# A change to a kernel

A Trainium2 kernel in Tile. Each change is traced through the code before it is run; then its result is given, and at the end why.

## The inputs

From the reference program:

~~~python
kernel_name = 'mk_adj_resnorm_d2_adj_64_6da680'
def setup_inputs(seed: int = 0):
    np.random.seed(seed)
    _w = jnp.asarray
    def _rec_inputs():
        import jax
        import jax.numpy as jnp
        _gk = jax.random.key(seed)
        x = -9.806e-05 + 1 * jax.random.normal(jax.random.fold_in(_gk, 1), (4096, 64), jnp.float32)
        _a = jax.random.bernoulli(jax.random.fold_in(_gk, 2), 0.00390625, (4096, 4096))
        _af = _a.astype(jnp.float32)
        adj = _af
        return x, adj
    x, adj = _rec_inputs()
    def _L0_gnn_setup():
        import jax, jax.numpy as jnp
        import numpy as np
        N, D_IN, D_OUT = (8192, 64, 64)
        MAX_NEIGH = 100
        DECAY = 0.5
        key = jax.random.key(seed)
        k1, k2, k3, k4 = jax.random.split(key, 4)
        stdv = 1.0 / np.sqrt(D_OUT)
        inputs = {'input': jax.random.normal(k1, (N, D_IN), dtype=jnp.float32), 'adj': jax.random.randint(k2, (N, N), 0, 2).astype(jnp.float32), 'weight': jax.random.uniform(k3, (D_IN, D_OUT), minval=-stdv, maxval=stdv, dtype=jnp.float32), 'bias': jax.random.uniform(k4, (D_OUT,), minval=-stdv, maxval=stdv, dtype=jnp.float32)}
        return inputs
    _L0_gnn_all = _L0_gnn_setup()
    _L0_gnn_in = {k: v for k, v in _L0_gnn_all.items() if k in ('weight', 'bias', )}
    del _L0_gnn_all
    def _L1_gnn_setup():
        import jax, jax.numpy as jnp
        import numpy as np
        N, D_IN, D_OUT = (16384, 64, 64)
        AVG_DEG = 32.0
        L2_EPS = 1e-12
        key = jax.random.key(seed)
        kx, ka, kw, kb = jax.random.split(key, 4)
        X = jax.random.normal(kx, (N, D_IN), dtype=jnp.float32)
        adj = (jax.random.uniform(ka, (N, N)) < AVG_DEG / N).astype(jnp.float32)
        bound = 1.0 / np.sqrt(2 * D_IN)
        W = jax.random.uniform(kw, (2 * D_IN, D_OUT), dtype=jnp.float32, minval=-bound, maxval=bound)
        b = jax.random.uniform(kb, (D_OUT,), dtype=jnp.float32, minval=-bound, maxval=bound)
        return {'X': X, 'adj': adj, 'W': W, 'b': b}
    _L1_gnn_all = _L1_gnn_setup()
    _L1_gnn_in = {k: v for k, v in _L1_gnn_all.items() if k in ('W', 'b', )}
    del _L1_gnn_all
    return {
        "x": x,
        "adj": adj,
        "L0_gnn_weight": _L0_gnn_in["weight"],
        "L0_gnn_bias": _L0_gnn_in["bias"],
        "L1_gnn_W": _L1_gnn_in["W"],
        "L1_gnn_b": _L1_gnn_in["b"],
    }
~~~

## The kernel

This version passes the check below.

~~~python
from collections import defaultdict
from contextlib import ExitStack
import concourse.bass as bass
import concourse.tile as tile
from concourse import mybir
from concourse.bass import ts
from concourse._compat import with_exitstack
F32 = mybir.dt.float32
BF16 = mybir.dt.bfloat16
FP16 = mybir.dt.float16
F8 = mybir.dt.float8e4
I16 = mybir.dt.int16
I32 = mybir.dt.int32
AF = mybir.ActivationFunctionType
ALU = mybir.AluOpType
AX = mybir.AxisListType
PE = mybir.EngineType.PE
ACT = mybir.EngineType.Activation
DVE = mybir.EngineType.DVE
POOL = mybir.EngineType.Pool
SP = mybir.EngineType.SP
P = 128
R = 512
TB = R // P
KB = 4
H = P // 2
MAX_NEIGH = 100
STEP = 128.0
W_EXP = 127 - MAX_NEIGH
LO = 2048.0
LN_EPS = 1e-5
L2_EPS = 1e-12
QUOTA = 4
KEPT = 4
@with_exitstack
def adj_resnorm_kernel(
    ctx: ExitStack,
    tc: tile.TileContext,
    x: bass.AP,
    x_pairs: bass.AP,
    adjT: bass.AP,
    w0: bass.AP,
    b0: bass.AP,
    w1: bass.AP,
    b1: bass.AP,
    out: bass.AP,
):
    nc = tc.nc
    D = w0.shape[0]
    NG, NK = adjT.shape[0], adjT.shape[1]
    NB = NK * KB
    NH = 2 * NB
    NS = NG * NK
    PSUM = bass.MemoryType.PSUM
    const = ctx.enter_context(tc.tile_pool(name="const", bufs=1))
    a16p = ctx.enter_context(tc.tile_pool(name="a16", bufs=23))
    a8p = ctx.enter_context(tc.tile_pool(name="a8", bufs=KEPT * (NK - KEPT)))
    wp = ctx.enter_context(tc.tile_pool(name="wp", bufs=2))
    epi = ctx.enter_context(tc.tile_pool(name="epi", bufs=2))
    one = ctx.enter_context(tc.tile_pool(name="one", bufs=3))
    small = ctx.enter_context(tc.tile_pool(name="small", bufs=2))
    ps_v = ctx.enter_context(tc.tile_pool(name="ps_v", bufs=2, space=PSUM))
    ps_a = ctx.enter_context(tc.tile_pool(name="ps_a", bufs=1, space=PSUM))
    ps_m = ctx.enter_context(tc.tile_pool(name="ps_m", bufs=2, space=PSUM))
    ctx.enter_context(tc.manual_schedule(engines={PE, ACT, DVE, POOL, SP}))
    chunks = []
    for g in range(NG):
        n = 1 if g == 0 else 2 if g < 4 else 4
        chunks += [[(g, k) for k in range(k0, k0 - n, -1)] for k0 in range(NK - 1, -1, -n)]
    steps = [s for c in chunks for s in c]
    when = {s: i for i, s in enumerate(steps)}
    A = [[None] * NK for _ in range(NG)]
    loads = iter(steps)
    def load_next(n=1, pieces=1):
        for _ in range(n):
            s = next(loads, None)
            if s is None:
                return
            g, k = s
            a = a16p.tile([P, KB, R], BF16, tag="a16", name=f"a16_{g}_{k}")
            for h in range(pieces):
                qs = slice(h * KB // pieces, (h + 1) * KB // pieces)
                nc.gpsimd.dma_start(out=a[:, qs, :], in_=adjT[g, k][:, qs, :])
            A[g][k] = a
    x1 = const.tile([P, NB, D], F32, name="x1")
    xhl = const.tile([P, NB, 2 * D], FP16, name="xhl")
    x1hl = const.tile([P, NB, 2 * D], FP16, name="x1hl")
    c1 = const.tile([P, NB, D], F32, name="c1")
    xp = c1
    def load_xp(k):
        nc.gpsimd.dma_start(out=xp[:, ts(k, KB), :], in_=x_pairs[:, ts(k, KB), :])
    def load_x(g):
        nc.gpsimd.dma_start(out=x1[:, ts(g, TB), :], in_=x[:, ts(g, TB), :])
    load_next(1, pieces=2)
    dist = epi.tile([P, P], I32, tag="hT", name="dist")
    nc.gpsimd.iota(dist, [[1, P]], base=0, channel_multiplier=-1)
    load_next()
    of_p = epi.tile([P, P], I32, tag="y", name="of_p")
    nc.gpsimd.iota(of_p, [[2, KB], [2 * KB, 16], [1, 2]], base=0, channel_multiplier=-1)
    of_m = epi.tile([P, P], I32, tag="z", name="of_m")
    nc.gpsimd.iota(of_m, [[4, 2], [1, 2], [2 * KB, 16], [2, 2]], base=0, channel_multiplier=-1)
    load_xp(NK - 1)
    for k in range(NK - 2, 2, -1):
        load_next()
        load_xp(k)
    idle = epi.tile([P, R], BF16, tag="near", name="idle")
    nc.vector.memset(idle, 0.0)
    PW = 2 * NK - 2
    pick = const.tile([P, PW + 32], BF16, name="pick")
    nc.vector.memset(pick, 0.0)
    nc.vector.memset(pick[0:H, PW : PW + 1], 1.0)
    nc.vector.memset(pick[H:P, PW + 1 : PW + 2], 1.0)
    ones = const.tile([P, 1], BF16, name="ones")
    nc.vector.memset(ones, 1.0)
    zero = const.tile([P, 1], F32, name="zero")
    nc.vector.memset(zero, 0.0)
    eps_ln = const.tile([P, 1], F32, name="eps_ln")
    nc.vector.memset(eps_ln, LN_EPS)
    ident = const.tile([P, P], F32, name="ident")
    nc.vector.tensor_scalar(ident, dist, 0.0, None, ALU.is_equal)
    has = epi.tile([P, P], BF16, tag="sq", name="has")
    nc.vector.tensor_scalar(has, of_p, 0.0, None, ALU.is_equal)
    past = epi.tile([P, P], BF16, tag="hT", name="past")
    nc.vector.tensor_scalar(past, of_m, 0.0, None, ALU.is_lt)
    mine = const.tile([P, 2 * NK, H], BF16, name="mine")
    for q in range(KB):
        rows = slice(q * 32, (q + 1) * 32)
        one_hot = ident[rows, q * 32 : q * 32 + 2 * NK].unsqueeze(2).to_broadcast([32, 2 * NK, H])
        if q % 2:
            nc.scalar.mul(mine[rows], one_hot, STEP)
        else:
            nc.vector.tensor_scalar(mine[rows], one_hot, STEP, None, ALU.mult)
    tri = const.tile([P, H], BF16, name="tri")
    for c in range(2):
        rows = slice(c * H, (c + 1) * H)
        nc.vector.tensor_scalar(tri[rows], dist[rows, rows], 0.0, -STEP, ALU.is_lt, ALU.mult)
        nc.vector.scalar_tensor_tensor(
            tri[rows], ident[rows, rows], STEP * MAX_NEIGH, tri[rows], ALU.mult, ALU.add
        )
    most = const.tile([P, 1], F32, name="most")
    nc.vector.memset(most, MAX_NEIGH)
    less = const.tile([P, 1], F32, name="less")
    nc.vector.memset(less, -STEP * MAX_NEIGH)
    w0_sb = const.tile([P, D], F32, name="w0_sb")
    wn_sb = const.tile([P, D], F32, name="wn_sb")
    w1_sb = const.tile([D + 1, 2 * D], F32, name="w1_sb")
    b0_sb = const.tile([P, D], F32, name="b0_sb")
    part = {}
    deg = const.tile([P, NB], F32, name="deg")
    least = const.tile([P, NB], F32, name="least")
    x1T = const.tile([D + 1, R], F32, name="x1T")
    nc.vector.memset(x1T[D : D + 1, :], 1.0)
    def load_weights():
        nc.sync.dma_start(out=w0_sb[0:D, :], in_=w0)
        nc.sync.dma_start(out=w0_sb[D:P, :], in_=w0)
        nc.sync.dma_start(out=b0_sb, in_=b0.partition_broadcast(P))
        nc.sync.dma_start(out=w1_sb[0:D, 0:D], in_=w1[0:D, :])
        nc.sync.dma_start(out=w1_sb[0:D, D : 2 * D], in_=w1[D : 2 * D, :])
        nc.sync.dma_start(out=w1_sb[D : D + 1, 0:D], in_=b1[None, :])
        nc.sync.dma_start(out=wn_sb[0:D, :], in_=w1[D : 2 * D, :])
        nc.sync.dma_start(out=wn_sb[D:P, :], in_=w1[D : 2 * D, :])
    xrs = {}
    def split_x(k):
        bs = ts(k, KB)
        nc.scalar.copy(xhl[:, bs, 0:D], xp[:, bs, :])
        xrs[k] = epi.tile([P, KB, D], F32, tag="z", name=f"xr_{k}")
        nc.gpsimd.tensor_tensor(xrs[k], xp[:, bs, :], xhl[:, bs, 0:D], ALU.subtract)
    def split_x_low(k):
        nc.vector.tensor_scalar(xhl[:, ts(k, KB), D : 2 * D], xrs[k], LO, None, ALU.mult)
    def prepare():
        nc.vector.tensor_scalar(w0_sb[0:D, :], w0_sb[0:D, :], 2.0**W_EXP, None, ALU.mult)
        nc.vector.tensor_scalar(w0_sb[D:P, :], w0_sb[D:P, :], 2.0**W_EXP / LO, None, ALU.mult)
        nc.vector.memset(w1_sb[D : D + 1, D : 2 * D], 0.0)
    def prepare_last():
        nc.vector.tensor_scalar(wn_sb[D:P, :], wn_sb[D:P, :], 1.0 / LO, None, ALU.mult)
    def add_b0(g):
        xs = x1[:, ts(g, TB), :]
        nc.gpsimd.tensor_tensor(xs, xs, b0_sb.unsqueeze(1).to_broadcast([P, TB, D]), ALU.add)
    cnt = {}
    cs = {}
    near = {}
    def count(g, k, first, last):
        if first:
            cnt[g] = ps_m.tile([P, R], F32, tag="m", name=f"cnt_{g}_{k}")
        for q in range(KB):
            nc.tensor.matmul(
                cnt[g][q * 32 : (q + 1) * 32, :],
                lhsT=pick[:, PW - 2 * k : PW - 2 * k + 32],
                rhs=A[g][k][:, q, :],
                start=first,
                stop=last,
            )
        if last:
            new = one.tile([P, R], BF16, tag="cs", name=f"cs_{g}_{k}")
            if g in cs:
                nc.vector.tensor_tensor(new, cnt[g], cs[g], ALU.add)
            else:
                nc.vector.tensor_copy(new, cnt[g])
            cs[g] = new
    def spread(g, k):
        pr = ps_m.tile([P, R], F32, tag="m", name=f"rep_{g}_{k}")
        nc.tensor.matmul(pr, lhsT=further, rhs=cs[g], start=True, stop=True)
        near[g] = epi.tile([P, R], BF16, tag="near", name=f"near_{g}_{k}")
        nc.scalar.activation(near[g], pr, AF.Relu, bias=most, scale=-1.0)
    halves = [slice(0, H), slice(H, P)]
    def weigh(g, k, nr):
        w = wp.tile([P, KB, R], I16, tag="w", name=f"w_{g}_{k}")
        v = [ps_v.tile([P, 2, R], F32, tag="v", name=f"v_{g}_{k}_{i}") for i in range(2)]
        for i in range(2):
            for r in range(2):
                for c in range(2):
                    nc.tensor.matmul(
                        v[i][halves[c], r, :],
                        lhsT=tri[halves[r], :],
                        rhs=A[g][k][halves[r], 2 * i + c, :],
                        start=True,
                        stop=False,
                    )
        for i in range(2):
            for r in range(2):
                rows = slice((2 * i + r) * 32, (2 * i + r + 1) * 32)
                nc.tensor.matmul(
                    v[i][:, r, :],
                    lhsT=mine[rows, 2 * k : 2 * k + 2, :],
                    rhs=nr[rows, :],
                    start=False,
                    stop=True,
                )
        nc.scalar.activation(w[:, 0:2, :], v[0], AF.Relu, bias=less)
        nc.vector.tensor_scalar(w[:, 2:4, :], v[1], -STEP * MAX_NEIGH, 0.0, ALU.add, ALU.max)
        return w
    acc0 = {}
    def gather(g, k, w):
        if k == NK - 1:
            acc0[g] = ps_a.tile([P, R], F32, tag="acc0", name=f"acc0_{g}")
        for q in range(KB):
            b = k * KB + q
            nc.tensor.matmul(
                acc0[g],
                lhsT=xhl[:, b, :],
                rhs=w[:, q, :].bitcast(BF16),
                start=(k, q) == (NK - 1, 0),
                stop=(k, q) == (0, KB - 1),
            )
    def second(acc, g, b, first, last):
        nc.tensor.matmul(acc, lhsT=x1hl[:, b, :], rhs=A[g][b // KB][:, b % KB, :], start=first, stop=last)
    to_keep = [(g, k, h) for g in range(KEPT) for k in range(NK - 1, KEPT - 1, -1) for h in range(2)]
    kept = {}
    def keep_next():
        if not to_keep:
            return
        g, k, h = to_keep.pop(0)
        if h == 0:
            kept[g, k] = a8p.tile([P, KB, R], F8, tag="a8", name=f"a8_{g}_{k}")
        qs = slice(h * KB // 2, (h + 1) * KB // 2)
        nc.scalar.copy(kept[g, k][:, qs, :], A[g][k][:, qs, :], saturate=False)
        if h == 1:
            A[g][k] = kept[g, k]
    jobs = [(0, 0, 2), (1, 0, 2), (2, 0, 2), (3, 0, 3), (2, 2, 4), (0, 2, 4), (1, 2, 4)]
    jobs += [(4, 0, 4), (5, 0, 5), (6, 0, 3)]
    have = {g: 0 for g in range(NG)}
    acc1 = {}
    todo = [(g, b, b == k0 * KB, b == k1 * KB - 1) for g, k0, k1 in jobs for b in range(k0 * KB, k1 * KB)]
    def ready(i, g, b):
        k = b // KB
        return i >= NK * (k + 1) + 6 and i >= when[g, k]
    def evict_part(g):
        acc = acc1.pop(g)
        if g in part:
            nc.vector.tensor_tensor(part[g], acc, part[g], ALU.add)
        else:
            part[g] = const.tile([P, R], F32, name=f"part_{g}")
            nc.vector.tensor_copy(part[g], acc)
    def some_sums(i, n):
        done = None
        while n and todo and done is None and ready(i, todo[0][0], todo[0][1]):
            g, b, first, last = todo.pop(0)
            if first:
                acc1[g] = ps_a.tile([P, R], F32, tag="acc1", name=f"acc_part_{g}_{b}")
            second(acc1[g], g, b, first, last)
            have[g] = b // KB + 1
            n -= 1
            if last:
                done = g
        return done
    ep = {}
    def root_a(v, eps, name):
        s = small.tile([P, v.shape[1]], F32, tag="s", name=f"s_{name}")
        nc.scalar.activation(s, v, AF.Sqrt, bias=eps)
        return s
    def root_b(s, v, eps, name):
        q = small.tile([P, v.shape[1]], F32, tag="q", name=f"q_{name}")
        nc.vector.tensor_tensor(q, s, s, ALU.mult)
        nc.vector.scalar_tensor_tensor(q, q, eps, v, ALU.add, ALU.add)
        r = small.tile([P, v.shape[1]], F32, tag="r", name=f"r_{name}")
        nc.vector.reciprocal(q, q)
        nc.vector.scalar_tensor_tensor(r, s, 2.0, q, ALU.mult, ALU.mult)
        return r
    def moments(y, name):
        n = y.shape[1]
        st = small.tile([P, n, 6], F32, tag="st", name=f"st_{name}")
        mv = small.tile([P, n, 2], F32, tag="mv", name=f"mv_{name}")
        for t in range(n):
            nc.vector.bn_stats(st[:, t, :], y[:, t, :])
        for t in range(n):
            nc.vector.bn_aggr(mv[:, t, :], st[:, t, :])
        return mv
    def first_hT(g):
        ep["hT", g] = epi.tile([P, R], F32, tag="hT", name=f"hT0_{g}")
        nc.scalar.copy(ep["hT", g], acc0[g])
    def first_pz(g):
        pz = ep["pz", g] = ps_m.tile([P, TB, D + 1], F32, tag="m", name=f"pz0_{g}")
        for t in range(TB):
            nc.tensor.matmul(pz[:, t, 0:D], lhsT=ep["hT", g][:, ts(t, P)], rhs=w0_sb, start=True, stop=True)
        for t in range(TB):
            nc.tensor.matmul(pz[:, t, D : D + 1], lhsT=cs[g][:, ts(t, P)], rhs=ones, start=True, stop=True)
    def first_y(g):
        pz = ep["pz", g]
        y = ep["y", g] = epi.tile([P, TB, D], F32, tag="y", name=f"y0_{g}")
        nc.vector.tensor_tensor(y, pz[:, :, 0:D], x1[:, ts(g, TB), :], ALU.add)
        nc.vector.tensor_scalar(deg[:, ts(g, TB)], pz[:, :, D], 1.0, 1.0, ALU.add, ALU.max)
    def first_mv(g):
        ep["mv", g] = moments(ep["y", g], f"l0_{g}")
    def first_least(g):
        m = least[:, ts(g, TB)]
        nc.vector.tensor_scalar(m, deg[:, ts(g, TB)], L2_EPS, None, ALU.mult)
        nc.vector.tensor_tensor(m, m, m, ALU.mult)
    def first_s(g):
        ep["s", g] = root_a(ep["mv", g][:, :, 1], eps_ln, f"l0_{g}")
    def first_r(g):
        ep["r", g] = root_b(ep["s", g], ep["mv", g][:, :, 1], eps_ln, f"l0_{g}")
    def first_x1(g):
        mv, y, r = ep["mv", g], ep["y", g], ep["r", g]
        for t in range(TB):
            nc.vector.tensor_scalar(
                x1[:, g * TB + t, :], y[:, t, :], mv[:, t, 0:1], r[:, t : t + 1], ALU.subtract, ALU.mult
            )
    def first_hi(g):
        nc.scalar.copy(x1hl[:, ts(g, TB), 0:D], x1[:, ts(g, TB), :])
    def first_xl(g):
        xl = ep["xl", g] = epi.tile([P, TB, D], F32, tag="z", name=f"xl_{g}")
        nc.vector.tensor_tensor(xl, x1[:, ts(g, TB), :], x1hl[:, ts(g, TB), 0:D], ALU.subtract)
    def first_lo(g):
        nc.scalar.mul(x1hl[:, ts(g, TB), D : 2 * D], ep["xl", g], LO)
    def first_px(g):
        px = ep["px", g] = ps_m.tile([D, R], F32, tag="m", name=f"px_{g}")
        for t in range(TB):
            nc.tensor.transpose(px[:, ts(t, P)], x1[:, g * TB + t, :], ident)
    def first_x1T(g):
        nc.scalar.copy(x1T[0:D, :], ep["px", g])
    def first_pu(g):
        pu = ep["pu", g] = ps_m.tile([P, TB, 2 * D], F32, tag="m", name=f"pu_{g}")
        for t in range(TB):
            nc.tensor.matmul(pu[:, t, :], lhsT=x1T[:, ts(t, P)], rhs=w1_sb, start=True, stop=True)
    def first_c1(g):
        pu = ep["pu", g]
        t1 = epi.tile([P, TB, D], F32, tag="sq", name=f"t1_{g}")
        nc.vector.tensor_tensor(t1, pu[:, :, 0:D], deg[:, ts(g, TB)].unsqueeze(2).to_broadcast([P, TB, D]), ALU.mult)
        nc.vector.tensor_tensor(c1[:, ts(g, TB), :], pu[:, :, D : 2 * D], t1, ALU.add)
    hooks = defaultdict(list)
    def at(i, engine, fn, *args):
        hooks[i, engine].append((fn, args))
    def run(i, engine):
        for fn, args in hooks.pop((i, engine), []):
            fn(*args)
    for k in range(NK):
        i = when[0, k]
        at(i, POOL, split_x, k)
        at(i, DVE, split_x_low, k)
    at(NK - 2, DVE, prepare)
    at(2 * NK + 2, DVE, prepare_last)
    for g in range(NG):
        at(NK * g + 3, POOL, load_x, g)
        at(NK * g + 7, POOL, add_b0, g)
    for g in range(NG - 1):
        i = NK * (g + 1)
        at(i + 1, ACT, first_hT, g)
        at(i + 1, PE, first_pz, g)
        at(i + 2, DVE, first_y, g)
        at(i + 2, DVE, first_mv, g)
        at(i + 3, "ACT, late", first_s, g)
        at(i + 4, DVE, first_r, g)
        at(i + 4, DVE, first_x1, g)
        at(i + 5, ACT, first_hi, g)
        at(i + 5, DVE, first_xl, g)
        at(i + 5, PE, first_px, g)
        at(i + 6, ACT, first_lo, g)
        at(i + 6, ACT, first_x1T, g)
        at(i + 6, PE, first_pu, g)
        at(i + 6, DVE, first_least, g)
        at(i + 8, DVE, first_c1, g)
    pi = ps_m.tile([P, R], F32, tag="m", name="pi")
    for i in range(12):
        nc.tensor.matmul(pi, lhsT=idle[:, 0:P], rhs=idle, start=True, stop=True)
    pf = ps_m.tile([P, P], F32, tag="m", name="pf")
    nc.tensor.matmul(pf, lhsT=has[0:NH, :], rhs=past[0:NH, :], start=True, stop=True)
    further = const.tile([P, P], BF16, name="further")
    nc.vector.tensor_copy(further, pf)
    count(0, NK - 1, True, True)
    nc.vector.memset(w0_sb, 0.0)
    load_weights()
    spread(0, NK - 1)
    held = None
    for c, chunk in enumerate(chunks):
        ahead = chunks[c + 1] if c + 1 < len(chunks) else []
        n, m = len(chunk), len(ahead)
        shares = [ahead[i * m // n : (i + 1) * m // n] for i in range(n)]
        for i in range(0, n - 1, 2):
            shares[i : i + 2] = [shares[i] + shares[i + 1], []]
        nr = near[chunk[0][0]]
        for (g, k), share in zip(chunk, shares):
            i = when[g, k]
            run(i, ACT)
            run(i, POOL)
            load_next()
            if i < 3:
                load_xp(2 - i)
            w = weigh(g, k, nr) if i == 0 else None
            for s in share:
                count(*s, s == ahead[0], s == ahead[-1])
            w = w or weigh(g, k, nr)
            run(i, "ACT, late")
            done = some_sums(i, QUOTA)
            if share and share[-1] == ahead[-1]:
                spread(*ahead[-1])
            if i >= NK:
                keep_next()
            if held is not None:
                gather(*held)
            held = (g, k, w)
            run(i, PE)
            run(i, DVE)
            if done is not None:
                evict_part(done)
    assert not todo
    L = NG - 1
    acc = {}
    a_half, b_half = slice(0, R // 2), slice(R // 2, R)
    def own(g, b0, b1):
        for b in range(b0, b1):
            second(acc[g], g, b, b == have[g] * KB, b == NB - 1)
    def own_half(rows, b0, b1):
        for b in range(b0, b1):
            nc.tensor.matmul(
                acc[L, rows.start],
                lhsT=x1hl[:, b, :],
                rhs=A[L][b // KB][:, b % KB, rows],
                start=b == 0,
                stop=b == NB - 1,
            )
    def last_hT(g):
        ep["hT", g] = epi.tile([P, R], F32, tag="hT", name=f"hT1_{g}")
        if g in part:
            nc.vector.tensor_tensor(ep["hT", g], acc[g], part[g], ALU.add)
        else:
            nc.scalar.copy(ep["hT", g], acc[g])
    def half_hT(rows):
        if rows.start == 0:
            ep["hT", L] = epi.tile([P, R], F32, tag="hT", name=f"hT1_{L}")
        nc.scalar.copy(ep["hT", L][:, rows], acc[L, rows.start])
    def unit(*slabs):
        return "_".join(map(str, slabs)), [g * TB + t for g in slabs for t in range(TB)]
    def half_unit(h):
        return f"{L}{'ab'[h]}", [L * TB + 2 * h, L * TB + 2 * h + 1]
    def spans(bs):
        for t in range(0, len(bs), TB):
            n = min(TB, len(bs) - t)
            yield slice(t, t + n), slice(bs[t], bs[t] + n)
    def last_pz(u):
        name, bs = u
        pz = ep["pz1", name] = ps_m.tile([P, len(bs), D], F32, tag="m", name=f"pz1_{name}")
        for t, b in enumerate(bs):
            h = ep["hT", b // TB]
            nc.tensor.matmul(pz[:, t, :], lhsT=h[:, ts(b % TB, P)], rhs=wn_sb, start=True, stop=True)
    def last_z(u):
        name, bs = u
        z = ep["z", name] = epi.tile([P, len(bs), D], F32, tag="z", name=f"z_{name}")
        for t, c in spans(bs):
            nc.vector.tensor_tensor(z[:, t, :], ep["pz1", name][:, t, :], c1[:, c, :], ALU.add)
    def last_sq(u, on_act):
        name, bs = u
        z = ep["z", name]
        sq = ep["sq", name] = epi.tile([P, len(bs), D], F32, tag="sq", name=f"sq_{name}")
        if on_act:
            nc.scalar.activation(sq, z, AF.Relu)
            nc.scalar.activation(sq, sq, AF.Square)
        else:
            nc.vector.scalar_tensor_tensor(sq, z, 0.0, z, ALU.max, ALU.mult)
    def last_ss(u):
        name, bs = u
        ss = ep["ss", name] = small.tile([P, len(bs)], F32, tag="ss", name=f"ss_{name}")
        nc.vector.tensor_reduce(ss, ep["sq", name], AX.X, ALU.add)
        for t, c in spans(bs):
            nc.vector.tensor_tensor(ss[:, t], ss[:, t], least[:, c], ALU.max)
        ep["sn", name] = root_a(ss, zero, f"n_{name}")
    def last_rn(u):
        name, bs = u
        ep["rn", name] = root_b(ep["sn", name], ep["ss", name], zero, f"n_{name}")
    def last_y(u, on_pool):
        name, bs = u
        n = len(bs)
        y = ep["y1", name] = epi.tile([P, n, D], F32, tag="y", name=f"y1_{name}")
        rn = ep["rn", name].unsqueeze(2).to_broadcast([P, n, D])
        nc.vector.scalar_tensor_tensor(y, ep["z", name], 0.0, rn, ALU.max, ALU.mult)
        engine = nc.gpsimd if on_pool else nc.vector
        for t, c in spans(bs):
            engine.tensor_tensor(y[:, t, :], y[:, t, :], x1[:, c, :], ALU.add)
    def last_mv(u):
        name, bs = u
        mv = ep["mv1", name] = moments(ep["y1", name], f"l1_{name}")
        ep["s1", name] = root_a(mv[:, :, 1], eps_ln, f"l1_{name}")
    def last_r(u, on_act):
        name, bs = u
        mv = ep["mv1", name]
        r = ep["r1", name] = root_b(ep["s1", name], mv[:, :, 1], eps_ln, f"l1_{name}")
        if on_act:
            off = ep["off", name] = small.tile([P, len(bs)], F32, tag="off", name=f"off_{name}")
            nc.vector.scalar_tensor_tensor(off, mv[:, :, 0], -1.0, r, ALU.mult, ALU.mult)
    def last_o(u, on_act):
        name, bs = u
        y, mv, r = ep["y1", name], ep["mv1", name], ep["r1", name]
        o = wp.tile([P, len(bs), D], F32, tag="w", name=f"o_{name}")
        for t in range(len(bs)):
            if on_act:
                off = ep["off", name]
                nc.scalar.activation(
                    o[:, t, :], y[:, t, :], AF.Identity, bias=off[:, t : t + 1], scale=r[:, t : t + 1]
                )
            else:
                nc.vector.tensor_scalar(
                    o[:, t, :], y[:, t, :], mv[:, t, 0:1], r[:, t : t + 1], ALU.subtract, ALU.mult
                )
        for t, c in spans(bs):
            g, c0 = divmod(c.start, TB)
            nc.sync.dma_start(out=out[g][:, c0 : c0 + c.stop - c.start, :], in_=o[:, t, :])
    gather(*held)
    run(NS, DVE)
    first_hT(L)
    va = ps_v.tile([P, 2, R], F32, tag="v", name="va")
    vb = ps_v.tile([P, 2, R], F32, tag="v", name="vb")
    def acc_of(g, tag, rows=R, name=None):
        return ps_a.tile([P, rows], F32, tag=tag, name=f"acc_right_{name or g}")
    acc.update({5: va[:, 0, :], 2: vb[:, 0, :], 1: va[:, 1, :], 4: vb[:, 1, :]})
    acc[0] = acc_of(0, "acc1")
    last = L * KB
    own(5, 20, 24)
    first_pz(L)
    first_y(L)
    first_mv(L)
    first_s(L)
    first_r(L)
    first_x1(L)
    first_hi(L)
    first_xl(L)
    first_lo(L)
    first_least(L)
    own(5, 24, last)
    own(2, 16, last)
    first_px(L)
    first_x1T(L)
    own(0, 16, 24)
    own(5, last, NB)
    last_hT(5)
    own(2, last, NB)
    last_hT(2)
    first_pu(L)
    first_c1(L)
    u = unit(5, 2)
    last_pz(u)
    own(0, 24, NB)
    last_z(u)
    last_sq(u, True)
    last_hT(0)
    last_ss(u)
    own(1, 16, NB)
    last_rn(u)
    last_hT(1)
    last_y(u, True)
    own(4, 16, 24)
    v = unit(0, 1)
    last_pz(v)
    own(4, 24, NB)
    last_z(v)
    last_sq(v, True)
    last_mv(u)
    last_ss(v)
    last_hT(4)
    last_r(u, True)
    last_o(u, True)
    acc[3] = acc_of(3, "acc0")
    own(3, 12, NB)
    last_rn(v)
    last_y(v, True)
    last_hT(3)
    acc[6] = acc_of(6, "acc1")
    own(6, 12, 20)
    u = unit(4, 3)
    last_pz(u)
    last_mv(v)
    last_z(u)
    last_sq(u, True)
    last_r(v, True)
    last_ss(u)
    last_o(v, True)
    own(6, 20, NB)
    last_rn(u)
    last_y(u, True)
    last_hT(6)
    acc[L, 0] = acc_of(L, "acc0", R // 2, "7a")
    own_half(a_half, 0, NB // 2)
    last_mv(u)
    v = unit(6)
    last_pz(v)
    own_half(a_half, NB // 2, NB)
    last_r(u, True)
    last_z(v)
    last_sq(v, False)
    last_ss(v)
    half_hT(a_half)
    last_o(u, True)
    last_rn(v)
    last_y(v, True)
    acc[L, R // 2] = acc_of(L, "acc1", R // 2, "7b")
    own_half(b_half, 0, NB // 2)
    u, w = half_unit(0), half_unit(1)
    last_pz(u)
    own_half(b_half, NB // 2, NB)
    last_z(u)
    last_sq(u, False)
    last_ss(u)
    last_mv(v)
    last_rn(u)
    last_y(u, False)
    half_hT(b_half)
    last_pz(w)
    last_r(v, True)
    last_o(v, True)
    last_z(w)
    last_sq(w, False)
    last_ss(w)
    last_mv(u)
    last_rn(w)
    last_y(w, False)
    last_r(u, True)
    last_o(u, True)
    last_mv(w)
    last_r(w, False)
    last_o(w, False)
_INS = ["x", "x_pairs", "adjT", "L0_gnn_weight", "L0_gnn_bias", "L1_gnn_W", "L1_gnn_b"]
def kernel(**inputs):
    import numpy as np
    import concourse.bacc as bacc
    from concourse.bass_utils import run_bass_kernel_spmd
    n, d = inputs["x"].shape
    arrays = dict(inputs)
    a = np.asarray(arrays.pop("adj")).reshape(n // R, R, n // (KB * P), KB, P)
    arrays["adjT"] = a.transpose(0, 2, 4, 3, 1)
    v = np.asarray(inputs["x"])
    arrays["x"] = v.reshape(n // P, P, d).transpose(1, 0, 2)
    v = v.reshape(n // (2 * P), 2, 2, P // 2, d)
    arrays["x_pairs"] = v.transpose(1, 3, 0, 2, 4).reshape(P, n // P, d)
    nc = bacc.Bacc("TRN2", target_bir_lowering=False, num_devices=1)
    sent, args = {}, []
    for name in _INS:
        v = np.ascontiguousarray(arrays[name])
        sent[f"in_{name}_dram"] = v
        args.append(nc.dram_tensor(f"in_{name}_dram", v.shape, mybir.dt.from_np(v.dtype), kind="ExternalInput").ap())
    args.append(nc.dram_tensor("out_0_dram", (n // R, P, TB, d), F32, kind="ExternalOutput").ap())
    with tile.TileContext(nc) as tc:
        adj_resnorm_kernel(tc, *args)
    r = run_bass_kernel_spmd(nc, [sent], core_ids=[0])
    o = r.results[0]["out_0_dram"]
    return np.ascontiguousarray(o.transpose(0, 2, 1, 3)).reshape(n, d)
~~~

## The check

Each version is built for the chip and then run in the instruction-level simulator with its race detector on. The run must end, and the outputs must be finite and agree with the reference within bounds. A version can fail by a data race, a semaphore race, a deadlock, NaN or inf, wrong values, a read of memory that it has not written, or a refusal by the build. The simulator fills memory that was never written with NaN and refuses most reads of bytes that still belong to an earlier tile. Tile gives a tile its slot at its first write; tiles of one tag take their slots in the order in which the code first writes them, while other ready work may be reordered; a deadlock over slots is found when the kernel is built. The race detector takes semaphore waits and drains, with what follows from them, as order. Queue order serves between TensorE's matmuls and transposes, except in the row-tile case below; on another engine it does not order a compute instruction's write after an earlier compute instruction's read, whatever the distance. It also counts as data races, when nothing orders them, two engines on one PSUM bank and 32-partition quadrant, reads included; two matmuls from different row tiles of one tiling mode into one bank and quadrant; and two Pool instructions in which different Q7 cores both read or both write the same 16 partitions, the cores being counted from each operand's start partition. A wait on an engine's compute instruction covers its earlier compute instructions. Most reads of SBUF or PSUM bytes last written under another tensor's name are refused, padding included.

## Change 1, to the kernel above

~~~diff
--- before.py
+++ after.py
@@ -143,20 +143,24 @@
     nc.vector.memset(less, -STEP * MAX_NEIGH)
     w0_sb = const.tile([P, D], F32, name="w0_sb")
     wn_sb = const.tile([P, D], F32, name="wn_sb")
-    w1_sb = const.tile([D + 1, 2 * D], F32, name="w1_sb")
+    w1_sb = const.tile([P, 2 * D], F32, name="w1_sb")
+    w1_parts = const.tile([P, 3, 2 * D], BF16, name="w1_parts")
+    b1_sb = const.tile([P, D], F32, name="b1_sb")
     b0_sb = const.tile([P, D], F32, name="b0_sb")
     part = {}
     deg = const.tile([P, NB], F32, name="deg")
     least = const.tile([P, NB], F32, name="least")
-    x1T = const.tile([D + 1, R], F32, name="x1T")
-    nc.vector.memset(x1T[D : D + 1, :], 1.0)
+    x1T = const.tile([P, R], FP16, name="x1T")
+    ident16 = const.tile([P, P], FP16, name="ident16")
+    nc.vector.tensor_copy(ident16, ident)
     def load_weights():
         nc.sync.dma_start(out=w0_sb[0:D, :], in_=w0)
         nc.sync.dma_start(out=w0_sb[D:P, :], in_=w0)
         nc.sync.dma_start(out=b0_sb, in_=b0.partition_broadcast(P))
-        nc.sync.dma_start(out=w1_sb[0:D, 0:D], in_=w1[0:D, :])
-        nc.sync.dma_start(out=w1_sb[0:D, D : 2 * D], in_=w1[D : 2 * D, :])
-        nc.sync.dma_start(out=w1_sb[D : D + 1, 0:D], in_=b1[None, :])
+        for h in range(2):
+            for c in range(2):
+                nc.sync.dma_start(out=w1_sb[h * D : (h + 1) * D, c * D : (c + 1) * D], in_=w1[c * D : (c + 1) * D, :])
+        nc.sync.dma_start(out=b1_sb, in_=b1.partition_broadcast(P))
         nc.sync.dma_start(out=wn_sb[0:D, :], in_=w1[D : 2 * D, :])
         nc.sync.dma_start(out=wn_sb[D:P, :], in_=w1[D : 2 * D, :])
     xrs = {}
@@ -170,9 +174,13 @@
     def prepare():
         nc.vector.tensor_scalar(w0_sb[0:D, :], w0_sb[0:D, :], 2.0**W_EXP, None, ALU.mult)
         nc.vector.tensor_scalar(w0_sb[D:P, :], w0_sb[D:P, :], 2.0**W_EXP / LO, None, ALU.mult)
-        nc.vector.memset(w1_sb[D : D + 1, D : 2 * D], 0.0)
     def prepare_last():
         nc.vector.tensor_scalar(wn_sb[D:P, :], wn_sb[D:P, :], 1.0 / LO, None, ALU.mult)
+        nc.vector.tensor_scalar(w1_sb[D:P, :], w1_sb[D:P, :], 1.0 / LO, None, ALU.mult)
+        for j in range(3):
+            nc.vector.tensor_copy(w1_parts[:, j, :], w1_sb)
+            if j < 2:
+                nc.vector.tensor_tensor(w1_sb, w1_sb, w1_parts[:, j, :], ALU.subtract)
     def add_b0(g):
         xs = x1[:, ts(g, TB), :]
         nc.gpsimd.tensor_tensor(xs, xs, b0_sb.unsqueeze(1).to_broadcast([P, TB, D]), ALU.add)
@@ -263,7 +271,7 @@
     todo = [(g, b, b == k0 * KB, b == k1 * KB - 1) for g, k0, k1 in jobs for b in range(k0 * KB, k1 * KB)]
     def ready(i, g, b):
         k = b // KB
-        return i >= NK * (k + 1) + 6 and i >= when[g, k]
+        return i >= NK * (k + 1) + 7 and i >= when[g, k]
     def evict_part(g):
         acc = acc1.pop(g)
         if g in part:
@@ -343,20 +351,31 @@
     def first_lo(g):
         nc.scalar.mul(x1hl[:, ts(g, TB), D : 2 * D], ep["xl", g], LO)
     def first_px(g):
-        px = ep["px", g] = ps_m.tile([D, R], F32, tag="m", name=f"px_{g}")
+        px = ep["px", g] = ps_m.tile([P, R], FP16, tag="m", name=f"px_{g}")
         for t in range(TB):
-            nc.tensor.transpose(px[:, ts(t, P)], x1[:, g * TB + t, :], ident)
+            nc.tensor.transpose(px[:, ts(t, P)], x1hl[:, g * TB + t, :], ident16)
     def first_x1T(g):
-        nc.scalar.copy(x1T[0:D, :], ep["px", g])
+        nc.scalar.copy(x1T, ep["px", g])
     def first_pu(g):
         pu = ep["pu", g] = ps_m.tile([P, TB, 2 * D], F32, tag="m", name=f"pu_{g}")
         for t in range(TB):
-            nc.tensor.matmul(pu[:, t, :], lhsT=x1T[:, ts(t, P)], rhs=w1_sb, start=True, stop=True)
+            for j in range(3):
+                nc.tensor.matmul(
+                    pu[:, t, :], lhsT=x1T[:, ts(t, P)], rhs=w1_parts[:, j, :], start=j == 0, stop=j == 2
+                )
+    def first_b1(g):
+        nc.gpsimd.tensor_tensor(
+            c1[:, ts(g, TB), :],
+            deg[:, ts(g, TB)].unsqueeze(2).to_broadcast([P, TB, D]),
+            b1_sb.unsqueeze(1).to_broadcast([P, TB, D]),
+            ALU.mult,
+        )
     def first_c1(g):
-        pu = ep["pu", g]
+        pu, c = ep["pu", g], c1[:, ts(g, TB), :]
         t1 = epi.tile([P, TB, D], F32, tag="sq", name=f"t1_{g}")
         nc.vector.tensor_tensor(t1, pu[:, :, 0:D], deg[:, ts(g, TB)].unsqueeze(2).to_broadcast([P, TB, D]), ALU.mult)
-        nc.vector.tensor_tensor(c1[:, ts(g, TB), :], pu[:, :, D : 2 * D], t1, ALU.add)
+        nc.vector.tensor_tensor(t1, pu[:, :, D : 2 * D], t1, ALU.add)
+        nc.gpsimd.tensor_tensor(c, c, t1, ALU.add)
     hooks = defaultdict(list)
     def at(i, engine, fn, *args):
         hooks[i, engine].append((fn, args))
@@ -383,11 +402,12 @@
         at(i + 4, DVE, first_x1, g)
         at(i + 5, ACT, first_hi, g)
         at(i + 5, DVE, first_xl, g)
-        at(i + 5, PE, first_px, g)
         at(i + 6, ACT, first_lo, g)
-        at(i + 6, ACT, first_x1T, g)
-        at(i + 6, PE, first_pu, g)
+        at(i + 6, PE, first_px, g)
         at(i + 6, DVE, first_least, g)
+        at(i + 7, POOL, first_b1, g)
+        at(i + 7, ACT, first_x1T, g)
+        at(i + 7, PE, first_pu, g)
         at(i + 8, DVE, first_c1, g)
     pi = ps_m.tile([P, R], F32, tag="m", name="pi")
     for i in range(12):
@@ -556,9 +576,11 @@
     first_least(L)
     own(5, 24, last)
     own(2, 16, last)
+    own(0, 16, 20)
     first_px(L)
+    first_b1(L)
     first_x1T(L)
-    own(0, 16, 24)
+    own(0, 20, 24)
     own(5, last, NB)
     last_hT(5)
     own(2, last, NB)
~~~

### Trace

**Step 1. Hunks in order.**
- Weights: `w1_sb` goes from `[D + 1, 2 * D]` to `[P, 2 * D]`. New const tiles are `w1_parts` `[P, 3, 2 * D]` BF16, `b1_sb` `[P, D]` F32 and `ident16` FP16. `x1T` becomes `[P, R]` FP16 and loses its row of ones.
- `load_weights`: four DMAs fill both halves of `w1_sb`, and one broadcasts `b1`.
- `prepare` loses its memset. `prepare_last` gains the scaling of `w1_sb[D:P]` and the loop that writes `w1_parts`.
- `ready`: the offset goes from 6 to 7.
- `first_px`, `first_x1T`, `first_pu`: transpose of `x1hl` into an FP16 PSUM tile of tag "m", copy to `x1T`, three matmuls per block.
- `first_b1` (Pool) seeds `c1`; `first_c1` adds through `t1` and then on Pool.
- Hooks: `first_px` at i+6; `first_b1`, `first_x1T` and `first_pu` at i+7.
- Tail: `own(0, 16, 20)` moves before `first_px(L)`, and `first_b1(L)` is added.

**Step 2. Does SBUF still hold it?** NB = 32, NK = 8, NG = 8.
- Pools: a16 23 × 4096 = 94208; a8 16 × 2048 = 32768; wp 8192; epi 2 × (4 × 2048 + 1024) = 18432; one 3072. Sum 156672.
- small: 2 × (5 × 32 + 192 + 64) = 832.
- const before: four large tiles 32768, seven `part_*` tiles 14336, the rest padded to 32 bytes 6784. Sum 53888.
- Total before: 211392. The change adds 768 + 256 + 256 and drops 1024 from `x1T`, giving 211648.

The Trainium skill's SBUF page gives about 208 KiB usable. The margin is about 1,200 bytes, so it fits.

**Step 3. Are `w1_sb` and `b1_sb` filled?** For h = 0, 1 and c = 0, 1 the DMAs write rows 0:64 and 64:128, columns 0:64 and 64:128. All 128 × 128 elements are written. The broadcast fills `b1_sb`. The removed memset only zeroed the old bias row, which no longer exists, and b1 × deg now comes from `first_b1`.

**Step 4. `ident16`.** `nc.vector.tensor_copy(ident16, ident)` stands after `nc.vector.tensor_scalar(ident, dist, 0.0, ...)`, under the same tile name. Zeros and ones are exact in FP16. Closed.

**Step 5. Is the FP16 transpose legal?** The PSUM page says transposes write the input dtype uncast, and that a 2-byte transpose writes pairs. Each output is `px[:, ts(t, P)]`: unit step, 128 elements, starting at t × 256 bytes. Every pair is therefore an aligned word. The tile is 1024 bytes, within one bank. ScalarE reads it at FP16, and reads may use any dtype. Legal.

**Step 6. Is `x1hl` complete before the transpose?** For g = 0, `first_hi` is at 13 and `first_lo` at 14, both on ACT; `first_px` runs at 14 on PE. In the loop `run(i, ACT)` precedes `run(i, PE)`, so the transpose is written after both halves and Tile orders the read. `ready` at +7 starts one trip after the low half is written.

**Step 7. Who writes `w1_parts` before its first read?** The writer is this loop in `prepare_last`:
`nc.vector.tensor_copy(w1_parts[:, j, :], w1_sb)`
No other line writes that tile. Its hook is `at(2 * NK + 2, DVE, prepare_last)`, so it is issued at step 18.

The reader is `rhs=w1_parts[:, j, :]` in `first_pu`, hooked by `at(i + 7, PE, first_pu, g)` with `i = NK * (g + 1)`. By hand:
- g = 0: i = 8, so `first_pu(0)` runs at step 15.
- g = 1: i = 16, so step 23.
- g = 6: i = 56, so step 63.
- g = 7: in the tail.

The trips g = 1 to 7 follow step 18. Trip g = 0 does not: its twelve matmuls are written three steps before any write of `w1_parts`.

**Step 8. Could something else reorder or cover that read?** `run` pops hooks exactly at `(i, engine)`, and `steps` is enumerated so that `when` rises by one per trip. Step 15 is traced before step 18. Dependencies come from access history, so a read traced before a write makes the later write wait for the read, not the other way round. The diff does not touch the line that hooks `prepare_last`, and the hunk offsets agree on both sides of it (+19). `w1_parts` receives no memset and no DMA. The old `first_pu(0)` read `w1_sb`, filled by `load_weights` before the loop and by the memset in `prepare`, so the old lateness of `prepare_last` concerned only `wn_sb`, used in the tail. The fault stands: `first_pu(0)` reads bytes that no instruction has written, which the simulator holds as NaN.

**Step 9. Remaining places.**
- Split values: `w1_sb` minus each BF16 part is a float32 residue, and 1/LO is a power of two. Three parts cover about 24 bits, so the arithmetic would be sound once written.
- `pu`: for each t, j = 0 starts and j = 2 stops, one group at a time, with disjoint columns. The three matmuls of a group are consecutive, so clearing the bank's bits at the next t harms nothing.
- `first_b1(0)` at 15 writes `c1[:, 0:4]`, which is `xp`. The last `xp` read, `split_x(0)`, is at step 7. `deg` was written at step 10. All operands are SBUF, legal on Pool, and every operand starts at partition 0, so each Q7 core keeps its own partitions.
- Slots of "m": `px` at 14 is read by `first_x1T` at 15, before `pu` is written. `pu` is freed by `first_c1` at 16. The chunk's counter tile takes the other slot. No cycle appears.
- Tail: `own(0, 16, 20)` then `own(0, 20, 24)` and later `own(0, 24, NB)` keep block order, with the start at 16 unchanged.

**Step 10. Forecast.** The certain fault is the read of `w1_parts` at step 15, ahead of its only writer at step 18. It does not depend on timing. A NaN in `c1` for slab 0 would be the consequence, but the unwritten read is met first. How the builder treats a read of a tile that has no first write yet is not stated in the Trainium skill; a build refusal is the smaller possibility. The expected failure is a read of never-written memory.

Verdict before the run: it reads memory that it has not written, or goes out of bounds (chance of passing: 3 in 100).

### Result

The version read memory that it had not written, or went out of bounds.

~~~text
RuntimeError: Attempt to read data for sbuf tensor w1_parts_150 (id: 34) accessed memory that's uninitialized
~~~

## Trying a fix

Steps 7 and 8 found this: the uninitialized `w1_parts_150` is the tile `w1_parts`, read by `first_pu(0)` at step 15 before `prepare_last`, hooked at 18, writes it. The writer has to come before that PE hook; step 11 satisfies this and follows the weight DMAs.

~~~diff
--- before.py
+++ after.py
@@ -388,5 +388,5 @@
         at(i, DVE, split_x_low, k)
     at(NK - 2, DVE, prepare)
-    at(2 * NK + 2, DVE, prepare_last)
+    at(NK + 3, DVE, prepare_last)
     for g in range(NG):
         at(NK * g + 3, POOL, load_x, g)
~~~

At step 11 all three parts are written before `first_pu(0)` at 15, so Tile makes the matmuls wait for them. The inputs come from DMAs issued before the loop, and `wn_sb` is read only in the tail, so no new cycle appears and no space is added. What remains is a fault hidden by the refused read, in the FP16 transpose, the Pool additions or the later `ready` offset; recounting the a16 releases shows enough free slots. Chance of passing: 88 in 100.

The patched version passed the check.

The patched version passed, though it was not run on a chip: moving the hook to step 11 cures the fault, since the twelve matmuls of slab 0 now wait for written parts. It gives up no line of the change; the scaling, three copies and two subtractions are only issued seven steps earlier. The hook could also stand at another step up to 14, as DVE hooks run after PE hooks within a trip. The pass covers the hunks together and proves none alone.

## Why change 1 failed

The rule: the order in which the code is traced sets the dependency, so a read traced before the only write never waits for it. It comes from the code, and the simulator refuses most reads of unwritten bytes.

Before the change, `first_pu` read `w1_sb`, whose DMAs `load_weights()` issues before the loop. `prepare_last` scaled only `wn_sb`, first used in the tail, so its late hook was harmless.

By the code, a chip would build slab 0's `c1` from leftover SBUF bytes (not run).

The trace in hindsight. Step 7 decided it, and step 8 closed the ways out; both hold. Recounted: 211648 bytes of SBUF with about 1,200 to spare, `first_lo(0)` at 14, the last `xp` read at 7.

Step 10 left open whether the builder would refuse the read. The result settles that: the program was built and the simulator stopped it. The patched version keeps the transposes, the Pool adds and the "m" slots, and it passed the check with them.

To carry over. When a loop-time reader is switched to a tile filled by a late, hook-scheduled preparation, compute the step of the writer's hook and of the first reader's hook, and check that the write is traced first.
